# A change to a kernel

A Trainium2 kernel in raw Bass. Each change is traced through the code before it is run; then its result is given, and at the end why.

## The inputs

From the reference program:

~~~python
kernel_name = 'mk_xattn_ffn_d4_seqx_r8_c1eb67'
~~~

The reference program's inputs, by name, type and shape:

~~~text
x: float32 [4, 256, 256]
ctx_2048: float32 [4, 1601, 256]
pos_BxS2: int32 [4, 1601]
itok_BxS_4096_4607: int32 [4, 256]
L0_xattn_W_qkv: float32 [768, 256]
L0_xattn_W_o: float32 [256, 256]
L0_xattn_beta_q: float32 []
L0_xattn_beta_k: float32 []
L0_xattn_gate: float32 []
L0_xattn_log_tau: float32 []
L0_ffn_W1: float32 [8, 256, 512]
L0_ffn_b1: float32 [8, 512]
L0_ffn_W2: float32 [8, 512, 512]
L0_ffn_b2: float32 [8, 512]
L0_ffn_W3: float32 [8, 512, 256]
L0_ffn_b3: float32 [8, 256]
L0_ffn_Wg: float32 [256, 8]
L0_ffn_bg: float32 [8]
L1_xattn_Wq: float32 [2048, 256]
L1_xattn_Wk: float32 [512, 256]
L1_xattn_Wv: float32 [512, 256]
L1_xattn_Wo: float32 [256, 2048]
L1_xattn_q_norm_w: float32 [128]
L1_xattn_k_norm_w: float32 [128]
L1_ffn_weight: float32 [256, 256]
L1_ffn_scale_weight: float32 [256]
L1_ffn_bias: float32 [256]
L2_xattn_q_w: float32 [256, 256]
L2_xattn_q_b: float32 [256]
L2_xattn_k_w: float32 [256, 256]
L2_xattn_k_b: float32 [256]
L2_xattn_v_w: float32 [256, 256]
L2_xattn_v_b: float32 [256]
L2_xattn_k_img_w: float32 [256, 256]
L2_xattn_k_img_b: float32 [256]
L2_xattn_v_img_w: float32 [256, 256]
L2_xattn_v_img_b: float32 [256]
L2_xattn_o_w: float32 [256, 256]
L2_xattn_o_b: float32 [256]
L2_xattn_norm_q_w: float32 [256]
L2_xattn_norm_k_w: float32 [256]
L2_xattn_norm_k_img_w: float32 [256]
L2_ffn_Wg: float32 [256, 8]
L2_ffn_W1: float32 [8, 256, 352]
L2_ffn_W3: float32 [8, 256, 352]
L2_ffn_W2: float32 [8, 352, 256]
L2_ffn_sw1: float32 [256, 352]
L2_ffn_sw3: float32 [256, 352]
L2_ffn_sw2: float32 [352, 256]
L3_xattn_Wq: float32 [256, 2048]
L3_xattn_Wk: float32 [256, 512]
L3_xattn_Wv: float32 [256, 512]
L3_xattn_Wo: float32 [2048, 256]
L3_xattn_q_norm_w: float32 [128]
L3_xattn_k_norm_w: float32 [128]
L3_ffn_w_gate: float32 [256, 8]
L3_ffn_w_gate_up: float32 [8, 256, 256]
L3_ffn_w_down: float32 [8, 128, 256]
L3_ffn_w_sh_gate_up: float32 [256, 1024]
L3_ffn_w_sh_down: float32 [512, 256]
~~~

## The kernel

This version passes the check below. Parts that the changes do not touch are left out, as marked.

~~~python
from contextlib import ExitStack
import concourse.bass as bass
import numpy as np
from concourse import mybir
from concourse.alu_op_type import AluOpType as ALU
F32 = mybir.dt.float32
F32R = mybir.dt.float32r
I32 = mybir.dt.int32
U32 = mybir.dt.uint32
ACT = mybir.ActivationFunctionType
AX = mybir.AxisListType
P = 128
B, S, D = 4, 256, 256
CTX = 1601
CTXP = CTX + 1
DC = D // P
QT = S // P
TT = B * QT
CTILES = -(-CTX // P)
CLAST = CTX - (CTILES - 1) * P
# ... lines 21 to 24 left out
class Step:
    def __init__(self, eng, sem):
        self.eng, self.sem, self.n = eng, sem, 0
    def __call__(self, ins):
        self.n += 1
        ins.then_inc(self.sem, 1)
        self.eng.wait_ge(self.sem, self.n)
class Stage:
    def __init__(self, nc, name):
        self.nc, self.name, self.ctx, self.sems = nc, name, ExitStack(), []
    def __enter__(self):
        return self
    def __exit__(self, *exc):
        self.clear()
        self.ctx.close()
    def sb(self, name, shape, dt=F32):
        return self.ctx.enter_context(self.nc.sbuf_tensor(f"{self.name}_{name}", shape, dt))
    def sem(self, name):
        s = self.ctx.enter_context(self.nc.semaphore(f"{self.name}_{name}"))
        self.sems.append(s)
        return s
    def clear(self):
        nums = sorted(s.num for s in self.sems)
        starts = [n for n in nums if n - 1 not in nums]
        for a in starts:
# ... lines 50 to 59 stand in the diff
                pool.wait_ge(made, 1)
                pool.affine_select(out=m.ident[:, :], in_=m.ident[:, :], compare_op=ALU.not_equal, fill=1.0,
                                   base=0, pattern=[[-1, P]], channel_multiplier=1).then_inc(made, 1)
                pool.memset(m.nhalf[:, :], -0.5).then_inc(made, 1)
                pool.memset(m.onesf[:, :], 1.0).then_inc(made, 1)
# ... lines 65 to 70 stand in the diff
def batch_tokens(m, b):
    return m.x_slots[:, bass.ds(b * QT + QT, QT), :]
def token_tile(m, b, q):
    return m.x_slots[:, bass.ds(b * QT + QT + q, 1), :].rearrange("p a d -> p (a d)")
NORM_SEMS = "loaded extra step var rstd turned hi lo".split()
def norm_block(nc, st, m, x_sb, zt_hi, zt_lo, tiles, x_src, sems, scratch, extra_loads=(), name="norm"):
# ... lines 77 to 81 left out
    with nc.Block(name=name) as block:
        @block.sync
        def _(sp):
            if x_src is not None:
                sp.dma_start(x_sb[:, :, :], x_src).then_inc(loaded, 16)
            for dst, src in extra_loads:
                sp.dma_start(dst, src).then_inc(extra, 16)
            if extra_loads:
                sp.wait_ge(extra, 16 * len(extra_loads))
        @block.vector
        def _(dve):
# ... lines 93 to 105 left out
            for t in range(tiles):
                dve.tensor_scalar(z[:, t, :], x_sb[:, t, :], mv[:, t, 0:1], rstd[:, 1, t:t + 1],
                                  ALU.subtract, ALU.mult).then_inc(dstep, 1)
            step.n += tiles
            for k in range(n_banks):
                dve.wait_ge(hi_done, k + 1)
                dve.tensor_tensor(zt_lo[:, :, :].rearrange("p c n -> p (c n)")[:, k * 512:(k + 1) * 512],
                                  m.ps[:, k, :],
                                  zt_hi[:, :, :].rearrange("p c n -> p (c n)")[:, k * 512:(k + 1) * 512]
                                  .bitcast(F32), ALU.subtract).then_inc(lo_done, 1)
        @block.gpsimd
        def _(pool):
            pool.wait_ge(var_ok, 1)
            pool.tensor_tensor(rstd[:, 1, :], rstd[:, 0, :], m.nhalf[:, 0:1].to_broadcast([P, tiles]),
                               ALU.pow).then_inc(rstd_ok, 1)
        @block.tensor
        def _(pe):
            for i, (c, t) in enumerate(slots):
                pe.wait_ge(dstep, 2 * tiles + t + 1)
                ins = pe.transpose(m.ps[:, i // per, (i % per) * P:(i % per + 1) * P],
                                   z[:, t, c * P:(c + 1) * P], m.ident[:, :])
                if i % per == per - 1:
                    ins.then_inc(turned, 1)
        @block.scalar
        def _(act):
            for k in range(n_banks):
                act.wait_ge(turned, k + 1)
                act.activation(zt_hi[:, :, :].rearrange("p c n -> p (c n)")[:, k * 512:(k + 1) * 512],
                               m.ps[:, k, :], ACT.Copy).then_inc(hi_done, 1)
def split_weights(nc, st, name, parts, arrived, w_hi, w_lo, more_loads=None, pool_work=None):
    with nc.Block(name=name) as block:
        @block.sync
        def _(sp):
            for (full, _halves, src), got in zip(parts, arrived):
                sp.dma_start(full, src).then_inc(got, 16)
            if more_loads is not None:
                more_loads(sp)
        if pool_work is not None:
            @block.gpsimd
            def _(pool):
                pool_work(pool)
        @block.scalar
        def _(act):
            for (full, halves, _src), got in zip(parts, arrived):
                act.wait_ge(got, 16)
                act.activation(halves[0], full, ACT.Copy).then_inc(w_hi, 1)
        @block.vector
        def _(dve):
            for i, (full, halves, _src) in enumerate(parts):
                dve.wait_ge(w_hi, i + 1)
                dve.tensor_tensor(halves[1], full, halves[0].bitcast(F32), ALU.subtract).then_inc(w_lo, 1)
    st.clear()
def memory_attention(nc, m, w):
# ... lines 159 to 176 stand in the diff
        knob = st.sb("knob", [P, 12])
        qt = [st.sb(f"qt{i}", [P, DC, S], F32R) for i in range(2)]
        negm = st.sb("negm", [P, QT])
        raw = [st.sb(f"raw{i}", [P, QT, CTX]) for i in range(2)]
        work = st.sb("work", [P, CTX])
        best = st.sb("best", [P, 8])
        expd = st.sb("expd", [P, QT, CTX])
# ... lines 184 to 191 stand in the diff
            st.sem(n) for n in "item_ready item_hi item_rest item_free s_ready raw_ok neg_ok exp_ok mask_ok".split()]
        minus_ok, pt_turned, pt_ok, o_ready, o_hi, o_lo, y_ready, y_done = [
            st.sem(n) for n in "minus_ok pt_turned pt_ok o_ready o_hi o_lo y_ready y_done".split()]
        GATE, TAU, BQ, BK = range(4)
# ... lines 196 to 203 stand in the diff
                c, t0, t1 = TURN[k]
                a, e = t0 * P, min(t1 * P, CTX)
                return [half[:, c, a:e] for half in ct], e - a
# ... lines 207 to 251 stand in the diff
                        for c in range(DC):
                            for q in range(QT):
                                ins = pe.matmul(out[:, (c * QT + q) * P:(c * QT + q + 1) * P],
                                                z[:, q, c * P:(c + 1) * P], m.ident[:, :], start=(c + q == 0),
                                                stop=False, is_transpose=True, skip_group_check=True)
                    else:
                        pe.wait_ge(w_lo, 1)
                        pe.wait_ge(item_free, number(b, ("NX", 0)) + 1)
                        n = 0
                        for c in range(DC):
                            for s, v in HALVES:
                                ins = pe.matmul(out[:, 0:S], wr[v][:, 0, c * D + k * P:c * D + (k + 1) * P],
                                                zt[s][:, c, :], start=(n == 0), stop=(n == 3 * DC - 1))
                                n += 1
                    ins.then_inc(item_ready, 1)
# ... lines 267 to 275 stand in the diff
                    pe.wait_ge(item_hi, i + 1)
                    pe.matmul(bank(i)[:, 0:width], minus_r[:, :], hi, start=False, stop=True, skip_group_check=True)\
                      .then_inc(item_rest, 1)
# ... lines 279 to 294 stand in the diff
                                                ct[v][:, c, a:e], start=(n == 0), stop=(n == 3 * DC - 1))
                                n += 1
                    ins.then_inc(s_ready, 1)
                def turn_weights(b, q):
                    j = QT * b + q
                    pe.wait_ge(mask_ok, j + 1)
                    for k, (t0, t1) in enumerate(PT):
                        if k >= 2:
                            pe.wait_ge(pt_ok, j * len(PT) + k - 1)
                        elif j:
                            pe.wait_ge((o_lo, y_done)[k], j)
                        for t in range(t0, t1):
                            r = P if t < CTILES - 1 else CLAST
                            ins = pe.transpose(m.ps[0:r, 6 + k % 2, (t - t0) * P:(t - t0 + 1) * P],
                                               expd[:, q, t * P:t * P + r], m.ident[:, :])
                        ins.then_inc(pt_turned, 1)
                def weighted(b, q):
                    pe.wait_ge(pt_ok, len(PT) * (QT * b + q + 1))
# ... lines 313 to 319 stand in the diff
                    pe.wait_ge(w_lo, 2)
                    pe.wait_ge(o_lo, QT * b + q + 1)
                    n = 0
                    for c in range(DC):
                        for s, v in HALVES:
                            ins = pe.matmul(m.ps[:, 7, 0:D], ot[s][:, c, q * P:(q + 1) * P],
                                            wr[v][:, 1, c * D:(c + 1) * D], start=(n == 0), stop=(n == 3 * DC - 1))
                            n += 1
                    ins.then_inc(y_ready, 1)
                items(0)
                scores(0, 0)
                scores(0, 1)
# ... lines 332 to 341 stand in the diff
                    weighted(b, 1)
                    project(b, 1)
            @block.scalar
            def _(act):
                def high(b, task):
                    i = number(b, task)
                    (hi, _lo), width = parts(task)
                    act.wait_ge(item_ready, i + 1)
                    if task == ("CX", 0) and b:
                        act.wait_ge(ct_out, 32 * b)
                    act.activation(hi, bank(i)[:, 0:width], ACT.Copy).then_inc(item_hi, 1)
                def low(b, task):
                    i = number(b, task)
                    (_hi, lo), width = parts(task)
                    act.wait_ge(item_rest, i + 1)
# ... lines 357 to 372 stand in the diff
                    if b >= 2:
                        act.wait_ge(mask_ok, j - 2 * QT + 1)
                    act.activation(raw[b % 2][:, q, :], flat2(m.ps[:, 0:4, :])[:, 0:CTX], ACT.Copy).then_inc(raw_ok, 1)
                def exp(b, q):
                    j = QT * b + q
                    act.wait_ge(neg_ok, j + 1)
                    if b:
                        act.wait_ge(pt_turned, (j - QT + 1) * len(PT))
                    act.activation(expd[:, q, :], raw[b % 2][:, q, :], ACT.Exp, bias=negm[:, q:q + 1]).then_inc(exp_ok, 1)
                def take_weights(b, q):
                    j = QT * b + q
                    for k, (t0, t1) in enumerate(PT):
                        r = P if t1 < CTILES else CLAST
                        act.wait_ge(pt_turned, j * len(PT) + k + 1)
                        act.activation(pt[0:r, t0:t1, q * P:(q + 1) * P],
                                       m.ps[0:r, 6 + k % 2, 0:(t1 - t0) * P]
                                       .rearrange("p (t n) -> p t n", n=P), ACT.Copy).then_inc(pt_ok, 1)
                def take_output(b, q):
                    act.wait_ge(o_ready, QT * b + q + 1)
                    act.activation(ot[0][:, :, q * P:(q + 1) * P], m.ps[:, 6, 0:D]
                                   .rearrange("p (c n) -> p c n", c=DC), ACT.Copy).then_inc(o_hi, 1)
                act.activation(minus_r[:, :], m.ident[:, :], ACT.Copy, scale=-1.0).then_inc(minus_ok, 1)
# ... lines 395 to 404 stand in the diff
                    if b:
# ... lines 406 to 416 stand in the diff
            @block.gpsimd
            def _(pool):
                for i in range(2):
                    pool.memset(ct[i][:, :, CTX:CTXP].bitcast(F32), 0.0).then_inc(zeroed, 1)
                for b in range(B):
                    pool.wait_ge(var_ok, b + 1)
                    pool.tensor_tensor(rstd[:, 1, :], rstd[:, 0, :], m.nhalf[:, 0:1].to_broadcast([P, QT]),
                                       ALU.pow).then_inc(rstd_ok, 1)
            @block.vector
            def _(dve):
# ... lines 427 to 435 left out
                def normalise(b):
                    dve.wait_ge(rstd_ok, b + 1)
                    if b:
                        dve.wait_ge(item_ready, number(b - 1, ("NX", 0)) + 1)
                    for q in range(QT):
                        dve.tensor_scalar(z[:, q, :], m.x[:, QT * b + q, :], mv[:, q, 0:1], rstd[:, 1, q:q + 1],
                                          ALU.subtract, ALU.mult).then_inc(z_ok, 1)
# ... lines 443 to 460 left out
                def output_low(b, q):
                    dve.wait_ge(o_hi, QT * b + q + 1)
                    dve.tensor_tensor(ot[1][:, :, q * P:(q + 1) * P],
                                      m.ps[:, 6, 0:D].rearrange("p (c n) -> p c n", c=DC),
                                      ot[0][:, :, q * P:(q + 1) * P].bitcast(F32), ALU.subtract)\
                       .then_inc(o_lo, 1)
                def add_output(b, q):
                    dve.wait_ge(y_ready, QT * b + q + 1)
# ... lines 469 to 477 stand in the diff
                step(dve.tensor_scalar(knob[:, 8:9], knob[:, 7:8], -1.0, 1.0, ALU.mult, ALU.add))
                step(dve.tensor_tensor(knob[:, 9:10], knob[:, 8:9], knob[:, BK:BK + 1], ALU.mult))
                step(dve.scalar_tensor_tensor(out=knob[:, 10:11], in0=knob[:, 7:8], scalar=knob[:, BQ:BQ + 1],
# ... lines 481 to 490 stand in the diff
                        if r == 0 and b + 1 < B:
                            row_stats(b + 1)
                        if r == 1 and b + 1 < B:
                            normalise(b + 1)
# ... lines 495 to 505 left out
                output_low(B - 1, 1)
                add_output(B - 1, 1)
HD = 128
KVH, REP = 4, 4
# ... lines 510 to 560 left out
def grouped_attention(nc, m, name, w, rope):
# ... lines 562 to 572 left out
    KB = [(t0, min(t0 + 4, KT)) for t0 in range(0, KT, 4)]
# ... lines 574 to 577 left out
    with Stage(nc, name) as st:
# ... lines 579 to 588 left out
        wf = [st.sb(f"wf{k}", [P, n]) for k, n in enumerate((DC * 2 * HD, DC * REP * HD, REP * D))]
        wr = [[st.sb(f"wr{k}{i}", [P, n], F32R) for i in range(2)]
# ... lines 591 to 617 left out
        once, zeroed = st.sem("once"), st.sem("zeroed")
        pos_in, rows_ok, angles, tab_ok = [st.sem(n) for n in "pos_in rows_ok angles tab_ok".split()]
        (x_in, ct_in, pre0, pre1, pre2, stored, w_hi, w_lo, dstep, pstep, var_ok, nrstd_ok, z_ok,
         item_ready, item_act, item_free, k_scaled, q_scaled, k_ready, q_normed, r_ready, neg_done, diag_done,
         st_ready, exp_done, seeded, pv_done, o_done, x_done, x_copied) = [st.sem(n) for n in (
# ... lines 623 to 626 left out
        with nc.Block(name=f"{name}_once") as block:
            @block.sync
            def _(sp):
                loads = [(qw[:, :], w["qw"].partition_broadcast(P)), (kw[:, :], w["kw"].partition_broadcast(P)),
                         (wf[0][:, :], w["wkv"][0]), (wf[1][:, :], w["wq"][0])]
                if rope:
                    loads.append((invf[:, :], w["inv_freq"].partition_broadcast(P)))
                for dst, src in loads:
                    sp.dma_start(dst, src).then_inc(once, 16)
                sp.wait_ge(once, 16 * len(loads))
            @block.gpsimd
            def _(pool):
                for i in range(2):
                    pool.memset(v_rows[i][:, :, HD:VW], 1.0).then_inc(zeroed, 1)
                    if NKP > NK:
                        pool.memset(kts[i][0][:, NK:NKP].bitcast(F32), 0.0).then_inc(zeroed, 1)
                if rope:
                    pool.memset(pos_i[:, :], 0).then_inc(zeroed, 1)
                pool.memset(k_rows[:, :, :], 0.0).then_inc(zeroed, 1)
                pool.memset(k_sq[:, :, :], 1.0).then_inc(zeroed, 1)
        st.clear()
        def run(label, turns, attend):
            flat = [task for turn in turns for task in turn]
            items = [t for t in flat if t[0] in ("PX", "NX", "KV", "Q", "KX", "QX", "OX", "Y", "NB")]
            number = {task: i for i, task in enumerate(items)}
# ... lines 652 to 663 left out
            def bank(task):
                return 2 + number[task] % 2
# ... lines 666 to 674 left out
            with nc.Block(name=label) as block:
                @block.sync
                def _(sp):
                    def load_positions(b):
# ... lines 679 to 681 left out
                        sp.dma_start(pos_i[CTILES - 1:CTILES, 0:CLAST],
                                     w["pos"][b:b + 1, full:CTX]).then_inc(pos_in, 16)
# ... lines 684 to 690 left out
                    def load_weights(g, k):
                        sp.dma_start(wf[k][:, :], (w["wkv"], w["wq"], w["wo"])[k][(g + 2) % KVH if k < 2 else g % KVH])\
                            .then_inc(pre[k], 16)
                    if not attend:
# ... lines 695 to 697 left out
                        sp.dma_start(x_n[:, :, :], m.x[:, 0:QT, :]).then_inc(x_in, 16)
                        for k in (0, 1):
                            sp.wait_ge(w_lo, splits[("W", KVH - 2, k)])
# ... lines 701 to 704 left out
                    def W(g, k):
                        if ("W", g + 1, k) in splits:
                            sp.wait_ge(w_lo, splits[("W", g, k)])
# ... lines 708 to 713 left out
                    def XC(g, _i):
                        b = g // KVH + 1
                        if b < B:
                            sp.wait_ge(x_copied, b)
                            sp.dma_start(x_n[:, :, :], m.x[:, b * QT:(b + 1) * QT, :]).then_inc(x_in, 16)
                    def KV(g, t):
                        if g % KVH == KVH - 2 and t == CTILES - 1 and g + KVH < GROUPS:
                            sp.wait_ge(item_ready, number[("KV", g, t)] + 1)
# ... lines 722 to 736 left out
                    sp.wait_ge(stored, 16 * (B - 1))
                @block.tensor
                def _(pe):
                    def begin(task):
                        i = number[task]
                        if i >= 2:
                            pe.wait_ge(item_free, i - 1)
                        return m.ps[:, bank(task), :]
                    def PX(g, _i):
                        out = begin(("PX", g, 0))
                        pe.wait_ge(rows_ok, turn_of_batch(g))
                        pe.transpose(out[:, 0:KT], pos_rows[:, :], m.ident[0:KT, 0:KT]).then_inc(item_ready, 1)
                    def NX(g, i):
# ... lines 750 to 756 left out
                    def KV(g, t):
                        out = begin(("KV", g, t))
                        at, r, own = tiles[t]
                        if t == 0:
                            if split_at(g, 0):
                                pe.wait_ge(w_lo, split_at(g, 0))
# ... lines 763 to 773 left out
                    def Q(g, q):
                        out = begin(("Q", g, q))
                        if split_at(g, 1):
                            pe.wait_ge(w_lo, split_at(g, 1))
                        if g in norms and q == 0:
                            pe.wait_ge(item_free, number[norms[g]] + 1)
# ... lines 780 to 787 left out
                    def KX(g, k):
                        out = begin(("KX", g, k))
                        pe.wait_ge(k_ready, normed_k[("KN", g, k)])
                        t0, t1 = KB[k]
# ... lines 792 to 810 left out
                    def Y(g, q):
                        out = begin(("Y", g, q))
                        if split_at(g, 2):
                            pe.wait_ge(w_lo, split_at(g, 2))
                        pe.wait_ge(item_free, number[("OX", g, 1)] + 1)
# ... lines 816 to 824 left out
                    def R(g, r):
# ... lines 826 to 829 left out
                        if r == 8:
                            pe.wait_ge(item_free, number[("KX", g, len(KB) - 1)] + 1)
# ... lines 832 to 843 left out
                    def scores(n):
# ... lines 845 to 887 left out
                def _(act):
                    def W(g, k):
                        if loaded(g, k):
                            act.wait_ge(pre[k], 16 * loaded(g, k))
                        if k == 2 and ("Y", g, 1) in number:
                            act.wait_ge(item_ready, number[("Y", g, 1)] + 1)
# ... lines 894 to 897 left out
                    def NX(g, i):
# ... lines 899 to 958 left out
                def _(pool):
# ... lines 960 to 964 left out
                    def KN(g, c):
                        t0, t1 = KB[c]
# ... lines 967 to 1000 left out
                def _(dve):
# ... lines 1002 to 1012 left out
                    def low(task, dst, hi, width):
                        src = begin(task)
                        dve.tensor_tensor(dst, src[:, 0:width], hi.bitcast(F32), ALU.subtract)\
                           .then_inc(item_free, 1)
# ... lines 1017 to 1025 left out
                    def NX(g, i):
# ... lines 1027 to 1048 left out
                    def KR(g, i):
                        c = i // 2
                        t0, t1 = KB[c]
# ... lines 1052 to 1174 left out
            def _(sp):
                sp.wait_ge(x_done, QT)
                sp.dma_start(m.x[:, (B - 1) * QT:B * QT, :], x_b[:, :, :]).then_inc(stored, 16)
                sp.wait_ge(stored, 16)
# ... lines 1179 to 1196 left out
            def _(act):
                for k in range(2):
                    act.wait_ge(item_ready, k + 1)
                    act.activation(ot[0][:, k * 512:(k + 1) * 512], m.ps[:, 2 + k, :], ACT.Copy).then_inc(item_act, 1)
            @block.vector
            def _(dve):
                for k in range(2):
                    dve.wait_ge(item_act, k + 1)
                    dve.tensor_tensor(ot[1][:, k * 512:(k + 1) * 512], m.ps[:, 2 + k, :],
                                      ot[0][:, k * 512:(k + 1) * 512].bitcast(F32), ALU.subtract).then_inc(item_free, 1)
                for q in range(QT):
                    dve.wait_ge(item_ready, 2 + q + 1)
                    dve.tensor_tensor(x_b[:, q, :], x_b[:, q, :], m.ps[:, 4 + q, 0:D], ALU.add).then_inc(x_done, 1)
# ... lines 1210 to 1223 left out
    def norm(self, nc, st, m, extra=()):
# ... lines 1225 to 1243 left out
        split, logits, dstep, shifted, exped, iota_ok = self.sems
        with nc.Block(name=f"{st.name}_route") as block:
            @block.scalar
            def _(act):
                act.activation(self.wg[0][:, :, :], self.wg_f[:, :, :], ACT.Copy).then_inc(split, 1)
                act.wait_ge(shifted, 1)
                act.activation(self.prob[:, :, :], self.logit[:, :, :], ACT.Exp).then_inc(exped, 1)
            @block.gpsimd
            def _(pool):
                pool.iota(self.iota_i[:, :], pattern=[[1, NE]], base=0, channel_multiplier=0).then_inc(iota_ok, 1)
# ... lines 1254 to 1311 left out
def gelu_experts(nc, m, w):
    H = 512
    HC = H // P
# ... lines 1315 to 1319 left out
    WN = cuts[4] + U
    with Stage(nc, "f0") as st:
# ... lines 1322 to 1335 left out
        after = st.sb("after", [P, NB, NE])
        of_f, of = st.sb("of_f", [P, 2, NB]), st.sb("of", [P, NB], U32)
        wf = st.sb("wf", [P, 3, WN])
        wr = [st.sb(f"wr{i}", [P, cuts[4]], F32R) for i in range(2)]
# ... lines 1340 to 1351 left out
        w_hi, w_hi2, w_lo, t_ready, zt_hi, zt_lo, h_ready, hi_done, lo_done, full_done, y_ready, y_done, added = [
# ... lines 1353 to 1356 left out
            def _(pool):
                pool.memset(got[:, 0, :], 0.0).then_inc(made, 1)
            @block.sync
            def _(sp):
                sp.wait_ge(made, 1)
                sp.dma_start(m.z_slots.rearrange("(p r) d -> p r d", p=P),
                             got[:, 0:1, :].to_broadcast([P, SLOTS // P, D])).then_inc(m.filled, 16)
# ... lines 1364 to 1369 left out
        with nc.Block(name="f0_experts") as block:
# ... lines 1371 to 1414 left out
            def _(sp):
                def load_rows(b):
                    if b >= 2:
                        sp.wait_ge(t_ready, b - 1)
                    sp.dma_start(zb[:, b % 2, :, :], m.z_slots[b * BS:(b + 1) * BS, :].rearrange("(q p) d -> p q d", p=P))\
                      .then_inc(z_in[b % 2], 16)
# ... lines 1421 to 1648 left out
def scaled_linear(nc, m, w):
    with Stage(nc, "f1") as st:
        f = FfnBase(st, m)
        wf = st.sb("wf", [P, DC, D])
        wr = [st.sb(f"wr{i}", [P, DC, D], F32R) for i in range(2)]
        scale = st.sb("scale", [P, D])
        bias = st.sb("bias", [P, D])
        w_full, w_hi, w_lo, y_ready, y_done, dstep = [
# ... lines 1657 to 1674 left out
            def _(act):
                act.wait_ge(w_full, 1)
                act.activation(wr[0][:, :, :], wf[:, :, :], ACT.Copy).then_inc(w_hi, 1)
# ... lines 1678 to 1692 left out
        self.wf = st.sb("u_wf", [P, 3, (DC * 2 + 2) * P])
        self.wr = [st.sb(f"u_wr{i}", [P, 3, (DC * 2 + 2) * P], F32R) for i in range(2)]
# ... lines 1695 to 1712 left out
            def _(sp):
                for u in loads:
                    if u >= 3:
                        sp.wait_ge(w_lo, u - 2)
                    sp.dma_start(self.wf[:, u % 3, :], src(u)).then_inc(arrived[u % 3], 16)
                for u in loads[-2:] if ahead else []:
                    sp.wait_ge(arrived[u % 3], load_count(u))
            @block.scalar
            def _(act):
                def split(u):
                    if u >= 2:
                        act.wait_ge(arrived[u % 3], load_count(u))
                    if u >= 3:
                        act.wait_ge(y_ready, TT * (u - 2))
                    act.activation(self.wr[0][:, u % 3, :], self.wf[:, u % 3, :], ACT.Copy).then_inc(w_hi, 1)
# ... lines 1728 to 1748 left out
                def split(u):
                    dve.wait_ge(w_hi, u + 1)
                    dve.tensor_tensor(self.wr[1][:, u % 3, :], self.wf[:, u % 3, :],
                                      self.wr[0][:, u % 3, :].bitcast(F32), ALU.subtract).then_inc(w_lo, 1)
# ... lines 1753 to 1838 left out
            def _(pool):
                pool.memset(comb[:, :, NE:], 1.0).then_inc(ones_ok, 1)
# ... lines 1841 to 1848 left out
def capacity_experts(nc, m, w):
    C = TOK // NE
    H = 352
    SIZES = [min(P, H - a) for a in range(0, H, P)]
    HC = len(SIZES)
    DROPPED = 4.0 * TOK
    EPB = 4
    with Stage(nc, "f2") as st:
# ... lines 1857 to 1870 left out
        wf = st.sb("wf", [P, EPB, 2 * DC * H + HC * D])
# ... lines 1872 to 1891 left out
            def _(pool):
                pool.memset(upper[:, :], 1.0).then_inc(made, 1)
                pool.wait_ge(made, 1)
                pool.affine_select(out=upper[:, :], in_=upper[:, :], compare_op=ALU.is_ge, fill=0.0, base=0,
                                   pattern=[[1, P]], channel_multiplier=-1).then_inc(made, 1)
                pool.iota(slot_i[:, :], pattern=[[1, NE * C]], base=0, channel_multiplier=0).then_inc(made, 1)
                pool.iota(row_i[:, :], pattern=[[C, NE]], base=0, channel_multiplier=1).then_inc(made, 1)
# ... lines 1899 to 1949 left out
            def _(act):
                act.activation(z_r[0][:, :, :], f.z[:, :, :], ACT.Copy).then_inc(split_z, 1)
                act.wait_ge(disp, TT)
                for c in range(DC):
                    act.activation(xd[:, c, :], flat2(m.ps[:, 1 + 2 * c:3 + 2 * c, :]), ACT.Copy).then_inc(xd_ok, 1)
# ... lines 1955 to 2059 left out
            def _(pe):
                for e in range(NE):
                    pe.wait_ge(dt_ok, e + 1)
                    for t in range(TT):
                        for i in range(2):
                            ins = pe.matmul(m.ps[:, t, 0:D], taken[:, e % 2, t * P:(t + 1) * P], oe[i][:, e, :],
                                            start=(e == 0 and i == 0), stop=(e == NE - 1 and i == 1))
                    ins.then_inc(dt_used, 1)
        st.clear()
def image_text_attention(nc, m, w):
    NH, HDS = 16, 16
    IMG = 257
    LEAST = 65
    K_HI, K_LO, NEG = 0, 2 * HDS, 3 * HDS
# ... lines 2074 to 2084 left out
    with Stage(nc, "a2") as st:
# ... lines 2086 to 2092 left out
        wr = [[st.sb(f"wr{k}{i}", [P, n], F32R) for i in range(2)] for k, n in enumerate(wide)]
# ... lines 2094 to 2106 left out
        parts = st.sb("parts", [P, QT, 4, 3])
# ... lines 2108 to 2115 left out
        w_hi, w_lo, small_in, zeroed, dstep, pstep = [st.sem(n) for n in "w_hi w_lo small_in zeroed dstep pstep".split()]
# ... lines 2117 to 2148 left out
        wf = k_rows[:, :, :].rearrange("p t d -> p (t d)")
# ... lines 2150 to 2160 left out
        ALL = KT + QT
        LOT = 4
        LEAD = 6
        PIPE = range(ALL + LEAD + 2)
        with nc.Fori(0, B) as b:
            with nc.Block(name="a2_keys") as block:
# ... lines 2167 to 2230 left out
                def _(act):
# ... lines 2232 to 2263 left out
                    for k in range(HP // 2):
                        act.wait_ge(turned, KT + k + 1)
                        dst, src = head_columns(k, m.ps[:, 4 + k, :], 0)
                        act.activation(dst, src, ACT.Copy).then_inc(ev_a, 1)
                @block.gpsimd
                def _(pool):
                    step = Step(pool, pstep)
                    pool.memset(q_st[:, :, :, NEG:].bitcast(F32), 0.0).then_inc(no_max, 1)
                    for t0 in range(0, ALL, LOT):
                        t1 = min(t0 + LOT, ALL)
                        pool.wait_ge(sq_done, t1)
# ... lines 2275 to 2282 left out
                def _(dve):
# ... lines 2284 to 2303 left out
                    def low(t):
# ... lines 2305 to 2307 left out
                        if t < KT:
                            g = tiles[t][2]
                            i = (t - FIRST[g]) % 2
                            dst, hi = (k_st[g][i][0:r, :, at:at + HDS] for at in (K_LO, K_HI))
                        else:
                            dst, hi = (q_st[:, t - KT, :, at:at + HDS] for at in (HDS, 0))
                        dve.tensor_tensor(dst, heads, hi.bitcast(F32), ALU.subtract).then_inc(lo_done, 1)
# ... lines 2315 to 2355 left out
            number = {task: k for k, task in enumerate(slots)}
# ... lines 2357 to 2359 left out
            with nc.Block(name="a2_attend") as block:
                @block.sync
                def _(sp):
                    nxt = (b + 1) % B
                    sp.dma_start(x_n[:, :, :], batch_tokens(m, nxt)).then_inc(x_in, 16)
                    for half, src in zip(ct, (m.ctx_hi, m.ctx_lo)):
                        sp.dma_start(flat2(half[:, :, :]).bitcast(F32), src[bass.ds(nxt, 1), :, :]
                                     .rearrange("a p n -> p (a n)")).then_inc(ct_in, 16)
                    sp.wait_ge(ct_in, 32)
                @block.gpsimd
                def _(pool):
                    pool.wait_ge(var_ok, 1)
                    pool.tensor_tensor(rstd[:, 1, :], rstd[:, 0, :], m.nhalf[:, 0:1].to_broadcast([P, QT]),
                                       ALU.pow).then_inc(nrstd_ok, 1)
                @block.tensor
                def _(pe):
# ... lines 2376 to 2396 left out
                    def scores(n):
# ... lines 2398 to 2429 left out
                    def NX(_i):
# ... lines 2431 to 2469 left out
                def _(act):
# ... lines 2471 to 2478 left out
                    for n in range(TURNS):
# ... lines 2480 to 2488 left out
                        if Q == QUADS - 1 and t == 5:
                            act.wait_ge(nx_ready, 1)
                            act.activation(flat2(zt[0][:, :, :]), slot(("NX", 0)), ACT.Copy).then_inc(nx_hi, 1)
                    act.wait_ge(or_turned, 1)
                    act.activation(flat2(ot[0]), slot(("OR", 0)), ACT.Copy).then_inc(or_hi, 1)
                @block.vector
                def _(dve):
# ... lines 2496 to 2523 left out
                    def row_stats():
                        dve.wait_ge(x_in, 16)
# ... lines 2526 to 2532 left out
                    def normalise():
                        dve.wait_ge(nrstd_ok, 1)
                        for q in range(QT):
                            dve.tensor_scalar(z[:, q, :], x_n[:, q, :], mv[:, q, 0:1], rstd[:, 1, q:q + 1],
                                              ALU.subtract, ALU.mult).then_inc(z_ok, 1)
                    def NX(_i):
                        dve.wait_ge(nx_hi, 1)
                        dve.tensor_tensor(flat2(zt[1][:, :, :]), slot(("NX", 0)), flat2(zt[0][:, :, :]).bitcast(F32),
                                          ALU.subtract).then_inc(nx_lo, 1)
# ... lines 2542 to 2585 left out
def lay_units(gate, up, down):
    gate, up, down = (np.asarray(a) for a in (gate, up, down))
# ... lines 2588 to 2642 left out
def run_layers(nc, m, d):
    def of(name):
        return {k[3:]: v for k, v in d.items() if k.startswith(name)}
    memory_attention(nc, m, of("a0_") | {"ctx": d["ctx"], "x": d["x"].rearrange("b (t p) d -> (b t) (p d)", p=P)})
# ... lines 2647 to 2653 left out
def build(nc, dram, out):
    class m:
        pass
    with ExitStack() as ctx:
        m.ident = ctx.enter_context(nc.sbuf_tensor("ident", [P, P], F32))
        m.ident_r = ctx.enter_context(nc.sbuf_tensor("ident_r", [P, P], F32R))
        m.ones_r = ctx.enter_context(nc.sbuf_tensor("ones_r", [P, P], F32R))
        m.onesf = ctx.enter_context(nc.sbuf_tensor("onesf", [P, P], F32))
        m.nhalf = ctx.enter_context(nc.sbuf_tensor("nhalf", [P, 1], F32))
        m.ps = ctx.enter_context(nc.psum_tensor("ps", [P, 8, 512], F32))
        m.x_slots = ctx.enter_context(nc.sbuf_tensor("x_slots", [P, QT + TT, D], F32))
        m.x = m.x_slots[:, QT:QT + TT, :]
        m.ctx_hi = nc.dram_tensor("ctx_hi", (B, P, DC * CTXP), F32, kind="Internal").ap()
        m.ctx_lo = nc.dram_tensor("ctx_lo", (B, P, DC * CTXP), F32, kind="Internal").ap()
        m.z_slots = nc.dram_tensor("z_slots", (SLOTS, D), F32, kind="Internal").ap()
        m.y_slots = nc.dram_tensor("y_slots", (SLOTS, D), F32, kind="Internal").ap()
# ... lines 2670 to 2676 stand in the diff
            with nc.Block(name="x_out") as block:
                @block.sync
                def _(sp):
                    sp.dma_start(out.rearrange("b (t p) d -> p (b t) d", p=P), m.x).then_inc(moved, 16)
                    sp.wait_ge(moved, 16)
def kernel(**inputs):
# ... lines 2683 to 2688 left out
    out = nc.dram_tensor("out_0", (B, S, D), F32, kind="ExternalOutput").ap()
# ... lines 2690 to 2692 left out
~~~

## The check

Each version is built for the chip and then run in the instruction-level simulator with its race detector on. The run must end, and the outputs must be finite and agree with the reference within bounds. A version can fail by a data race, a semaphore race, a deadlock, NaN or inf, wrong values, a read of memory that it has not written, or a refusal by the build. The simulator fills memory that was never written with NaN and refuses most reads of bytes that still belong to an earlier tile. The race detector takes semaphore waits and drains, with what follows from them, as order. Queue order serves between TensorE's matmuls and transposes, except in the row-tile case below; on another engine it does not order a compute instruction's write after an earlier compute instruction's read, whatever the distance. It also counts as data races, when nothing orders them, two engines on one PSUM bank and 32-partition quadrant, reads included; two matmuls from different row tiles of one tiling mode into one bank and quadrant; and two Pool instructions in which different Q7 cores both read or both write the same 16 partitions, the cores being counted from each operand's start partition. A wait on an engine's compute instruction covers its earlier compute instructions. Most reads of SBUF or PSUM bytes last written under another tensor's name are refused, padding included.

## Change 1, to the kernel above

~~~diff
--- before.py
+++ after.py
@@ -50,10 +50,13 @@
             e = next(n for n in range(a, a + len(nums) + 1) if n not in nums)
             self.nc.sync.sem_clear(range(a, e))
         self.nc.all_engine_barrier()
-def make_constants(nc, m):
+def make_constants(nc, m, load_first, load_weights):
     with Stage(nc, "const") as st:
         made = st.sem("made")
         with nc.Block(name="constants") as block:
+            @block.sync
+            def _(sp):
+                load_first(sp)
             @block.gpsimd
             def _(pool):
                 pool.memset(m.ident[:, :], 0.0).then_inc(made, 1)
@@ -65,6 +68,7 @@
                 pool.wait_ge(made, 4)
             @block.scalar
             def _(act):
+                load_weights(act)
                 act.wait_ge(made, 4)
                 act.activation(m.ident_r[:, :], m.ident[:, :], ACT.Copy).then_inc(made, 1)
                 act.activation(m.ones_r[:, :], m.onesf[:, :], ACT.Copy).then_inc(made, 1)
@@ -159,18 +163,19 @@
     CH = [(a, min(a + 512, CTXP)) for a in range(0, CTXP, 512)]
     ROUNDS = -(-TOPK_CTX // 8)
     AT = (TOPK_CTX - 1) % 8
-    TURN = [(c, t0, min(t0 + 4, CTILES)) for c in range(DC) for t0 in range(0, CTILES, 4)]
+    TURN = [(c, t0, min(t0 + 4, CTILES)) for t0 in range(0, CTILES, 4) for c in range(DC)]
     NT = len(TURN)
     PT = [(t0, min(t0 + 4, CTILES)) for t0 in range(0, CTILES, 4)]
     FULL = (CTILES - 1) * P
-    ITEMS = [("CX", 0), ("NX", 0)] + [("CX", k) for k in range(1, NT)] + [("Q", o) for o in range(DC)]
+    ITEMS = ([("CX", 0), ("CX", 1), ("NX", 0), ("CX", 2), ("CX", 3)] + [("Q", o) for o in range(DC)]
+             + [("CX", k) for k in range(4, NT)])
     NI = len(ITEMS)
     with Stage(nc, "a0") as st:
         zt = [st.sb(f"zt{i}", [P, DC, S], F32R) for i in range(2)]
         ct = [st.sb(f"ct{i}", [P, DC, CTXP], F32R) for i in range(2)]
         stats, mv, rstd, z = (st.sb("stats", [P, QT, 6]), st.sb("mv", [P, QT, 2]), st.sb("rstd", [P, 2, QT]),
                               st.sb("z", [P, QT, D]))
-        rows = [st.sb(f"rows{i}", [P, CTILES, D]) for i in range(2)]
+        rows = [st.sb(f"rows{i}", [P, CTILES, D]) for i in range(3)]
         wf = st.sb("wf", [P, 2, DC * D])
         wr = [st.sb(f"wr{i}", [P, 2, DC * D], F32R) for i in range(2)]
         minus_r = st.sb("minus_r", [P, P], F32R)
@@ -184,8 +189,9 @@
         rsum = st.sb("rsum", [P, 2, QT])
         pt = st.sb("pt", [P, CTILES, S])
         ot = [st.sb(f"ot{i}", [P, DC, S], F32R) for i in range(2)]
-        wq_in, wo_in, knobs_in, x_in, ct_out = [st.sem(n) for n in "wq_in wo_in knobs_in x_in ct_out".split()]
-        rows_in = [st.sem(f"rows_in{i}") for i in range(2)]
+        wq_in, wo_in, knobs_in, x_in, xs_in, ct_out = [st.sem(n) for n in "wq_in wo_in knobs_in x_in xs_in ct_out".split()]
+        rows_in = [st.sem(f"rows_in{i}") for i in range(B)]
+        first_rows = [st.sem(f"first_rows{i}") for i in range(len(PT) - 1)]
         w_scaled, w_hi, w_lo, kact, dstep, zeroed, coef_ok, var_ok, rstd_ok, z_ok = [
             st.sem(n) for n in "w_scaled w_hi w_lo kact dstep zeroed coef_ok var_ok rstd_ok z_ok".split()]
         item_ready, item_hi, item_rest, item_free, s_ready, raw_ok, neg_ok, exp_ok, mask_ok = [
@@ -196,8 +202,10 @@
         coef = knob[:, 11:12]
         def number(b, task):
             return b * NI + ITEMS.index(task)
+        def ring(i):
+            return 4 if i < NI else 2
         def bank(i):
-            return m.ps[:, 4 + i % 2, :]
+            return m.ps[:, 4 + i % ring(i), :]
         def parts(task):
             kind, k = task
             if kind == "CX":
@@ -207,45 +215,62 @@
             if kind == "NX":
                 return [flat2(half[:, :, :]) for half in zt], 512
             return [half[:, k, :] for half in qt], S
+        def load_first(sp):
+            xs = w["x"].rearrange("t (p d) -> p t d", p=P)
+            sp.dma_start(m.x[:, 0:QT, :], xs[:, 0:QT, :]).then_inc(x_in, 16)
+            for k, (t0, t1) in enumerate(PT[:-1]):
+                sp.dma_start(rows[0][:, t0:t1, :], w["ctx"][0, t0 * P:t1 * P, :].rearrange("(t p) d -> p t d", p=P))\
+                  .then_inc(first_rows[k], 16)
+            sp.dma_start(rows[0][0:CLAST, CTILES - 1, :], w["ctx"][0, FULL:CTX, :]).then_inc(rows_in[0], 16)
+            sp.dma_start(m.x[:, QT:TT, :], xs[:, QT:TT, :]).then_inc(xs_in, 16)
+        def load_weights(act):
+            for i, n in enumerate(("gate", "log_tau", "beta_q", "beta_k")):
+                act.dma_start(knob[:, i:i + 1], w[n].partition_broadcast(P)).then_inc(knobs_in, 16)
+            act.dma_start(wf[:, 0, :], w["wq"]).then_inc(wq_in, 16)
+            act.dma_start(wf[:, 1, :], w["wo"]).then_inc(wo_in, 16)
+        make_constants(nc, m, load_first, load_weights)
         with nc.Block(name="a0_all") as block:
             @block.sync
             def _(sp):
                 def load_rows(b):
-                    if b >= 2:
-                        sp.wait_ge(o_ready, QT * (b - 1))
-                    sp.dma_start(rows[b % 2][:, 0:CTILES - 1, :], w["ctx"][b, 0:FULL, :]
-                                 .rearrange("(t p) d -> p t d", p=P)).then_inc(rows_in[b % 2], 16)
-                    sp.dma_start(rows[b % 2][0:CLAST, CTILES - 1, :], w["ctx"][b, FULL:CTX, :])\
-                      .then_inc(rows_in[b % 2], 16)
-                load_rows(0)
-                sp.dma_start(m.x, w["x"].rearrange("t (p d) -> p t d", p=P)).then_inc(x_in, 16)
-                for i, n in enumerate(("gate", "log_tau", "beta_q", "beta_k")):
-                    sp.dma_start(knob[:, i:i + 1], w[n].partition_broadcast(P)).then_inc(knobs_in, 16)
-                sp.dma_start(wf[:, 0, :], w["wq"]).then_inc(wq_in, 16)
-                sp.dma_start(wf[:, 1, :], w["wo"]).then_inc(wo_in, 16)
-                load_rows(1)
-                for b in range(B):
+                    if b >= 3:
+                        sp.wait_ge(o_ready, QT * (b - 2))
+                    sp.dma_start(rows[b % 3][:, 0:CTILES - 1, :], w["ctx"][b, 0:FULL, :]
+                                 .rearrange("(t p) d -> p t d", p=P)).then_inc(rows_in[b], 16)
+                    sp.dma_start(rows[b % 3][0:CLAST, CTILES - 1, :], w["ctx"][b, FULL:CTX, :])\
+                      .then_inc(rows_in[b], 16)
+                def store(b):
                     sp.wait_ge(item_free, number(b, ("CX", NT - 1)) + 1)
                     for half, dst in zip(ct, (m.ctx_hi, m.ctx_lo)):
                         sp.dma_start(dst[b, :, :], flat2(half[:, :, :]).bitcast(F32)).then_inc(ct_out, 16)
-                    if b + 2 < B:
-                        load_rows(b + 2)
+                load_rows(1)
+                store(0)
+                load_rows(2)
+                store(1)
+                load_rows(3)
+                store(2)
+                store(3)
                 sp.wait_ge(ct_out, 32 * B)
             @block.tensor
             def _(pe):
                 def turn(b, task):
                     kind, k = task
                     i = number(b, task)
-                    if i >= 2:
-                        pe.wait_ge(item_free, i - 1)
+                    if i >= ring(i):
+                        pe.wait_ge(item_free, i - ring(i) + 1)
                     out = bank(i)
                     if kind == "CX":
                         c, t0, t1 = TURN[k]
-                        pe.wait_ge(rows_in[b % 2], 32 * (b // 2 + 1))
+                        if b:
+                            pe.wait_ge(rows_in[b], 32)
+                        elif t1 == CTILES:
+                            pe.wait_ge(rows_in[0], 16)
+                        else:
+                            pe.wait_ge(first_rows[t0 // 4], 16)
                         for t in range(t0, t1):
                             r = P if t < CTILES - 1 else CLAST
                             ins = pe.matmul(out[:, (t - t0) * P:(t - t0) * P + r],
-                                            rows[b % 2][0:r, t, c * P:(c + 1) * P], m.ident[0:r, 0:r],
+                                            rows[b % 3][0:r, t, c * P:(c + 1) * P], m.ident[0:r, 0:r],
                                             start=(t == t0), stop=False, is_transpose=True, skip_group_check=True)
                     elif kind == "NX":
                         pe.wait_ge(z_ok, QT * (b + 1))
@@ -267,9 +292,8 @@
                 def rest(b, task):
                     i = number(b, task)
                     (hi, _lo), width = parts(task)
-                    if i == 0:
+                    if i == NI:
                         pe.wait_ge(minus_ok, 1)
-                        pe.wait_ge(zeroed, 2)
                     if width % 2:
                         c, t0, _t1 = TURN[task[1]]
                         hi, width = ct[0][:, c, t0 * P:CTXP], width + 1
@@ -279,16 +303,19 @@
                 def items(b):
                     for j, task in enumerate(ITEMS):
                         turn(b, task)
-                        if j:
+                        if b and j:
                             rest(b, ITEMS[j - 1])
-                    rest(b, ITEMS[-1])
+                    if b:
+                        rest(b, ITEMS[-1])
                 def scores(b, q):
-                    if q == 0:
-                        pe.wait_ge(item_free, NI * (b + 1))
                     if QT * b + q:
                         pe.wait_ge(raw_ok, QT * b + q)
+                    elif b == 0:
+                        pe.wait_ge(zeroed, 2)
                     for k, (a, e) in enumerate(CH):
                         n = 0
+                        if q == 0:
+                            pe.wait_ge(item_free, max(number(b, ("Q", DC - 1)), number(b, ("CX", DC * (k + 1) - 1))) + 1)
                         for c in range(DC):
                             for s, v in HALVES:
                                 ins = pe.matmul(m.ps[:, k, 0:e - a], qt[s][:, c, q * P:(q + 1) * P],
@@ -313,7 +340,7 @@
                     for o in range(DC):
                         for t in range(CTILES):
                             r = P if t < CTILES - 1 else CLAST
-                            ins = pe.matmul(m.ps[:, 6, o * P:(o + 1) * P], rows[b % 2][0:r, t, o * P:(o + 1) * P],
+                            ins = pe.matmul(m.ps[:, 6, o * P:(o + 1) * P], rows[b % 3][0:r, t, o * P:(o + 1) * P],
                                             pt[0:r, t, q * P:(q + 1) * P], start=(t == 0), stop=(t == CTILES - 1))
                     ins.then_inc(o_ready, 1)
                 def project(b, q):
@@ -332,10 +359,10 @@
                 for b in range(B):
                     if b + 1 < B:
                         items(b + 1)
-                        scores(b + 1, 0)
                     turn_weights(b, 0)
                     weighted(b, 0)
                     if b + 1 < B:
+                        scores(b + 1, 0)
                         scores(b + 1, 1)
                     project(b, 0)
                     turn_weights(b, 1)
@@ -357,16 +384,11 @@
                     act.activation(lo, bank(i)[:, 0:width], ACT.Copy).then_inc(item_free, 1)
                 def items(b):
                     for j, task in enumerate(ITEMS):
-                        if b == 0 and task == ("Q", 0):
-                            act.wait_ge(wq_in, 16)
-                            act.wait_ge(coef_ok, 1)
-                            act.activation(wf[:, 0, :], wf[:, 0, :], ACT.Copy, scale=coef).then_inc(w_scaled, 1)
-                            act.wait_ge(w_scaled, 1)
-                            act.activation(wr[0][:, 0, :], wf[:, 0, :], ACT.Copy).then_inc(w_hi, 1)
                         high(b, task)
-                        if j:
+                        if b and j:
                             low(b, ITEMS[j - 1])
-                    low(b, ITEMS[-1])
+                    if b:
+                        low(b, ITEMS[-1])
                 def keep(b, q):
                     j = QT * b + q
                     act.wait_ge(s_ready, j + 1)
@@ -395,10 +417,15 @@
                 act.wait_ge(knobs_in, 64)
                 act.activation(knob[:, 4:5], knob[:, GATE:GATE + 1], ACT.Exp, scale=-1.0).then_inc(kact, 1)
                 act.activation(knob[:, 5:6], knob[:, TAU:TAU + 1], ACT.Exp).then_inc(kact, 1)
+                act.wait_ge(wq_in, 16)
+                act.wait_ge(coef_ok, 1)
+                act.activation(wf[:, 0, :], wf[:, 0, :], ACT.Copy, scale=coef).then_inc(w_scaled, 1)
+                act.wait_ge(w_scaled, 1)
+                act.activation(wr[0][:, 0, :], wf[:, 0, :], ACT.Copy).then_inc(w_hi, 1)
                 items(0)
-                keep(0, 0)
                 act.wait_ge(wo_in, 16)
                 act.activation(wr[0][:, 1, :], wf[:, 1, :], ACT.Copy).then_inc(w_hi, 1)
+                keep(0, 0)
                 exp(0, 0)
                 keep(0, 1)
                 for b in range(B):
@@ -406,11 +433,11 @@
                         exp(b, 0)
                     if b + 1 < B:
                         items(b + 1)
-                        keep(b + 1, 0)
                     take_weights(b, 0)
                     take_output(b, 0)
                     exp(b, 1)
                     if b + 1 < B:
+                        keep(b + 1, 0)
                         keep(b + 1, 1)
                     take_weights(b, 1)
                     take_output(b, 1)
@@ -469,9 +496,17 @@
                     dve.scalar_tensor_tensor(out=m.x[:, QT * b + q, :], in0=m.ps[:, 7, 0:D],
                                              scalar=rsum[:, 1, q:q + 1], in1=m.x[:, QT * b + q, :], op0=ALU.mult,
                                              op1=ALU.add).then_inc(y_done, 1)
+                def first_low(task):
+                    i = number(0, task)
+                    (hi, lo), width = parts(task)
+                    dve.wait_ge(item_hi, i + 1)
+                    dve.tensor_tensor(lo, bank(i)[:, 0:width], hi.bitcast(F32), ALU.subtract).then_inc(item_free, 1)
+                def weight_low(i):
+                    dve.wait_ge(w_hi, i + 1)
+                    dve.tensor_tensor(wr[1][:, i, :], wf[:, i, :], wr[0][:, i, :].bitcast(F32), ALU.subtract)\
+                       .then_inc(w_lo, 1)
                 dve.wait_ge(x_in, 16)
                 row_stats(0)
-                normalise(0)
                 dve.wait_ge(kact, 2)
                 step(dve.tensor_scalar(knob[:, 6:7], knob[:, 4:5], 1.0, None, ALU.add))
                 step(dve.reciprocal(knob[:, 7:8], knob[:, 6:7]))
@@ -481,10 +516,12 @@
                                               in1=knob[:, 9:10], op0=ALU.mult, op1=ALU.add))
                 dve.scalar_tensor_tensor(out=knob[:, 11:12], in0=knob[:, 10:11], scalar=D ** -0.5,
                                          in1=knob[:, 5:6], op0=ALU.mult, op1=ALU.mult).then_inc(coef_ok, 1)
-                for i in range(2):
-                    dve.wait_ge(w_hi, i + 1)
-                    dve.tensor_tensor(wr[1][:, i, :], wf[:, i, :], wr[0][:, i, :].bitcast(F32), ALU.subtract)\
-                       .then_inc(w_lo, 1)
+                normalise(0)
+                weight_low(0)
+                for task in ITEMS:
+                    first_low(task)
+                weight_low(1)
+                dve.wait_ge(xs_in, 16)
                 for b in range(B):
                     for r in range(ROUNDS):
                         largest(b, 0, r)
@@ -2670,7 +2707,6 @@
         m.filled, m.sent = (ctx.enter_context(nc.semaphore(n)) for n in ("filled", "sent"))
         m.w_in = [ctx.enter_context(nc.semaphore(f"expert_in{i}")) for i in range(3)]
         m.fetched = [ctx.enter_context(nc.semaphore(f"fetched{i}")) for i in range(8)]
-        make_constants(nc, m)
         run_layers(nc, m, dram)
         with Stage(nc, "xout") as st:
             moved = st.sem("moved")
~~~

### Trace

1. Hunks in order.
 - `make_constants` takes two loaders: SP gets `load_first`, ACT gets `load_weights`. The call moves from `build` into stage a0.
 - `TURN` becomes t-outer and `ITEMS` is reordered. `rows` goes from 2 to 3 buffers.
 - Semaphores: `xs_in` is new, `rows_in` becomes one per batch, and `first_rows` (3) is new.
 - `ring(i)` gives four banks (4..7) for i < NI, then two (4, 5).
 - SP load and store order is rewritten, and PE row waits are changed.
 - PE `rest` is now called only for b > 0. The `zeroed` wait moves to `scores`, and the `item_free` waits of `scores` become per chunk.
 - `scores(b+1,0)` and `keep(b+1,0)` move later.
 - ACT `items` calls `low` only for b > 0, and weight scaling is hoisted.
 - DVE gains `first_low` and `weight_low`, and `normalise(0)` moves.

2. Constants. CTILES = 13, CLAST = 65, FULL = 1536, PT = (0,4),(4,8),(8,12),(12,13), NT = 8. ITEMS is CX0, CX1, NX, CX2, CX3, Q0, Q1, CX4..CX7, so NI = 11, as before. TURN[6] = (0,12,13) and TURN[7] = (1,12,13).

3. Does the third `rows` buffer fit? It adds 13*256*4 = 13312 bytes. The large a0 tensors are ct 25632, rows 39936, raw 25616, expd 12808, pt 13312, work 6404, zt/qt/ot 12288, wf+wr 12288, and z with small tensors about 2.8 KB. Outside a0 there are x_slots 10240 and constants about 2 KB. The sum is near 163 KB, far below the roughly 208 KiB that the Trainium skill's SBUF page calls usable.

4. Constants block. `made` reaches 4 by Pool, then ACT adds its own. The inner Stage clears only `made`; x_in, first_rows and the others belong to `st`, so DMAs in flight keep their counts. `load_first` writes m.x slots 0..1 and 2..7 separately. `row_stats(0)` follows `dve.wait_ge(x_in, 16)`, and later slots follow `dve.wait_ge(xs_in, 16)`, which stands ahead of the loop with `row_stats(b + 1)`. `ident` is now written before a0_all, whose PE and ACT read it.

5. Row waits at b=0. Items with t0 = 0, 4, 8 wait on `first_rows[0..2]`, one DMA each at 16. Items with t0 = 12 wait `rows_in[0]` at 16, also a single DMA. For b ≥ 1, 32 is the full total of two DMAs on that batch's own semaphore. rows[0] is reloaded at b=3 after `sp.wait_ge(o_ready, QT * (b - 2))` = 2, both `weighted(0, q)`. These hold.

6. Ring at b=0. Item 4 takes bank 4 after `item_free >= 1`; item 10 takes bank 6 after 7, so item 6 is free. Across the change, item 11 takes bank 5 after 10 frees (the previous user is item 9), and item 12 takes bank 4 after 11 frees (the previous user is item 8). Could DVE and ACT meet on a bank? `first_low` waits `item_hi, i + 1`, which is ACT's completed read of that bank. No collision there.

7. First-batch progress. DVE: stats, kact 2, the steps, coef_ok, normalise(0) after rstd_ok, `weight_low(0)` after w_hi 1, then 11 `first_low`. ACT: kact, wq_in, coef_ok, w_hi, then `high` for items 0..10. PE item Q0 (i=5) needs w_lo 1 and item_free number(NX)+1 = 3, which items 0..2 give. No cycle. `item_free` ends at 11, incremented by DVE alone.

8. `scores(0,0)`: k=0 waits max(6,1)+1 = 7, k=1 waits 7, k=2 waits max(6,8)+1 = 9, k=3 waits 11. Each covers its ct columns, and the `zeroed` wait precedes column CTX. PE then runs `scores(0,1)` after raw_ok 1, from `keep(0,0)`. After that PE enters `items(1)`.

9. What does `item_rest` hold at this point? The printed increment is in `rest`: `pe.matmul(... minus_r ...).then_inc(item_rest, 1)`. In PE `items(0)` the calls are guarded by `if b and j:` and `if b:`, so no rest runs for batch 0. After items(0), item_rest = 0, where the earlier kernel had 11.

10. Was the consumer rebased? ACT `low` reads `i = number(b, task)` and `act.wait_ge(item_rest, i + 1)`. That line lies just outside the hunk, which begins at the activation after it, so it is unchanged. For b=1, CX0, i = 11 and the wait is 12.

11. Run batch 1.
 - PE turn(11): item_free ≥ 10, met; item_ready becomes 12.
 - PE turn(12), CX1: item_free ≥ 11, met; item_ready becomes 13.
 - PE rest(11): `minus_ok` met, item_hi ≥ 12. ACT's `high(11)` supplies it once ct_out reaches 32; store(0) waits item_free ≥ 11, which is met. item_rest becomes 1.
 - PE turn(13), NX: `item_free >= 13 - 2 + 1 = 12`. The value is 11.
 - ACT: high(11), high(12), then low(11): `item_rest >= 12`. The value is 1.

12. Can anything else move either semaphore? DVE's `first_low` loop over ITEMS is finished after 11 and is never called again. PE must pass turn(13) before issuing rest(12), and ACT must pass low(11) before its `item_free` increment. PE waits on ACT and ACT waits on PE. Even without turn(13)'s wait, PE could supply only 11 rests in batch 1, still short of 12. The DVE helper bodies at 427..435 and 443..460 are left out, but nothing printed increments item_rest outside `rest`.

13. Does ACT reach that place? `exp(0,0)` needs neg_ok from DVE, which works from raw_ok 1. `keep(0,1)` needs s_ready 2 from PE, given before items(1). So both queues arrive at the cycle on every schedule.

14. Remaining places, briefly. `turn_weights(0, 0)` uses banks 6 and 7 with no `o_lo` or `y_done` wait at j=0, but PE would already have waited item_free 11 in turn(12), covering items 7 and 10. Moving `scores(b+1,0)` after `weighted(b,0)` is matched by moving `keep(b+1,0)` after `take_output(b,0)`. wf[:,1,:] is read by ACT after wo_in and by DVE after w_hi 2. No earlier race shows.

15. Weighing. The loads, bank ring and first-batch handoff close. The `item_rest` count is absolute over all batches on the ACT side, while the PE side now skips batch 0's 11 increments. The forecast is a hang in batch 1: PE on item_free 12, ACT on item_rest 12. It is certain on every schedule, and no race or unwritten read was found ahead of it.

Verdict before the run: it deadlocks (chance of passing: 3 in 100).

### Result

The version deadlocked.

~~~text
DeadlockException: Deadlock detected!
simulate(): machine quiescent with 21 timeline(s) still parked — deadlock:
  core 0 I-1140: parked on SemWait { wait: SyncWait { sync_type: semaphore, id: 138, ant_name: Some("a0_item_rest"), wait_mode: sem_ge_imm, wait_value: Some(12), wait_reg: None }, receive_overhead_ns: 8 }
  core 0 I-114: parked on SemWait { wait: SyncWait { sync_type: semaphore, id: 139, ant_name: Some("a0_item_free"), wait_mode: sem_ge_imm, wait_value: Some(22), wait_reg: None }, receive_overhead_ns: 0 }
  core 0 I-1394: parked on SemWait { wait: SyncWait { sync_type: semaphore, id: 133, ant_name: Some("a0_var_ok"), wait_mode: sem_ge_imm, wait_value: Some(3), wait_reg: None }, receive_overhead_ns: 35 }
[cut]
~~~

## Trying a fix

Steps 10 and 11 found it: `a0_item_rest` parked at 12 is ACT's `low` for item 11. A repair can subtract batch 0's `NI` = 11 skipped increments. The `item_free` wait at 22 is SP's `store(1)`, downstream; the message is cut before PE's own wait.

~~~diff
--- before.py
+++ after.py
@@ -381,5 +381,5 @@
                     i = number(b, task)
                     (_hi, lo), width = parts(task)
-                    act.wait_ge(item_rest, i + 1)
+                    act.wait_ge(item_rest, i + 1 - NI)
                     act.activation(lo, bank(i)[:, 0:width], ACT.Copy).then_inc(item_free, 1)
                 def items(b):
~~~

`low` runs only from batch 1, so its waits become 1 to 33, matching PE's 33 `rest` calls. `low(11)` then raises `item_free` to 12 and frees PE's third turn. `item_hi` and `item_free` still count all batches. The remaining risk is the later `keep(b + 1, 0)`: `project(b, 0)` now depends on `exp(b, 1)`, and the vector order in lines 495 to 505 is left out. No space is added. Chance of passing: 86 in 100.

The patched version passed the check.

The pass confirms that the batch-1 hang is gone and that the later `keep(b + 1, 0)`, left open by the forecast, closes no cycle in the simulator; the patched version was not run on a chip. The patch cures the fault: each `low` again waits for its own `rest`, with no extra order, and no overlap or part of the change is given up. The change's other hunks were not tested alone.

## Why change 1 failed

An absolute wait must count the increments that are really issued: its count must be one that can be reached before the waiting instruction is needed, and it must cover the matmul whose result is read. The rule comes from the code's own counting. Before the change, batch 0 ran `rest` for every item, so `i + 1` was exact. A chip would hang too, since the wait can never be met; the Trainium skill's page on debugging hangs names unsatisfiable semaphore waits as a cause.

The trace in hindsight. The forecast was right, and by the real cause. Steps 9 to 11 decided it, and they hold against the code and the message.

Step 13 rests partly on left-out DVE lines for `neg_ok`; the parked ACT wait settles that ACT got there. Step 12 set aside unseen helper bodies, and the result bears it out. The pass of the patched version settles, for the simulator, that the loads, the ring handover and the score order raise no fault. The trace named no second fault, and the run showed none.

To carry over. When a change adds iterations to a semaphore's producer or takes some out, recompute every absolute wait on that semaphore, including unchanged lines outside the hunks, at every iteration that still uses it.
